# Group-norm statistics re-split around a pivot, with earlier row products, an activation warm-up and lighter chaining at each batch boundary

A Trainium2 kernel in raw Bass, reviewed for correctness before it was run.

## The reference

~~~python
import numpy as np
import jax
import jax.numpy as jnp
def _softmax(x, axis=-1):
    return jax.nn.softmax(x, axis=axis)
def _gelu(x):
    return jax.nn.gelu(x, approximate=True)
def _silu(x):
    return jax.nn.silu(x)
def _sigmoid(x):
    return jax.nn.sigmoid(x)
def _layernorm(x, axis=-1, eps=1e-5):
    m = jnp.mean(x, axis=axis, keepdims=True)
    v = jnp.var(x, axis=axis, keepdims=True)
    return (x - m) / jnp.sqrt(v + eps)
def _scatter_add(tgt, idx, src, axis=0):
    return tgt.at[idx].add(src)
def _segment_sum(src, seg, n):
    return jax.ops.segment_sum(src, seg, n)
kernel_name = 'mk_conv_preact_d1_conv_nhwc256_6165e3'
def setup_inputs(seed: int = 0):
    np.random.seed(seed)
    _w = jnp.asarray
    def _rec_inputs():
        import jax
        import jax.numpy as jnp
        _gk = jax.random.key(seed)
        x = 1.508e-05 + 1 * jax.random.normal(jax.random.fold_in(_gk, 1), (4, 256, 256, 256), jnp.float32)
        return x
    x = _rec_inputs()
    def _L0_conv_setup():
        import jax, jax.numpy as jnp
        import numpy as np
        DB4 = np.array([0.23037781330885523, 0.7148465705525415, 0.6308807679295904, -0.02798376941698385, -0.18703481171888114, 0.030841381835986965, 0.032883011666982945, -0.010597401784997278], dtype=np.float32)
        def _corr_valid(u, f):
            L = f.shape[0]
            B = int(np.prod(u.shape[:-1]))
            out = jax.lax.conv_general_dilated(u.reshape(B, 1, u.shape[-1]), f.reshape(1, 1, L), window_strides=(1,), padding='VALID', dimension_numbers=('NCW', 'OIW', 'NCW'))
            return out.reshape(u.shape[:-1] + (out.shape[-1],))
        def _recon_axis(s, w, h0, h1, axis):
            L = h0.shape[0]
            P = (L - 2) // 2 + 1
            x = jnp.stack([s, w])
            x = jnp.moveaxis(x, axis + 1, -1)
            N = x.shape[-1]
            x = jnp.concatenate([x[..., N - P:], x], axis=-1)[..., 1:]
            up = jnp.stack([jnp.zeros_like(x), x], axis=-1).reshape(x.shape[:-1] + (-1,))
            up = jnp.pad(up, [(0, 0)] * (up.ndim - 1) + [(0, 1)])
            y = _corr_valid(up[0], h0) + _corr_valid(up[1], h1)
            return jnp.moveaxis(y, -1, axis)
        key = jax.random.key(seed)
        x = jax.random.normal(key, (4, 256, 256, 256), dtype=jnp.float32)
        h = jnp.asarray(DB4)
        return {'x': x, 'h': h}
    _L0_conv_all = _L0_conv_setup()
    _L0_conv_in = {k: v for k, v in _L0_conv_all.items() if k in ('h', )}
    del _L0_conv_all
    return {
        "x": x,
        "L0_conv_h": _L0_conv_in["h"],
    }
def reference(x, L0_conv_h):
    import jax
    import jax.numpy as jnp
    def _L0_conv_ref(x, h):
        import jax, jax.numpy as jnp
        import numpy as np
        DB4 = np.array([0.23037781330885523, 0.7148465705525415, 0.6308807679295904, -0.02798376941698385, -0.18703481171888114, 0.030841381835986965, 0.032883011666982945, -0.010597401784997278], dtype=np.float32)
        def _corr_valid(u, f):
            L = f.shape[0]
            B = int(np.prod(u.shape[:-1]))
            out = jax.lax.conv_general_dilated(u.reshape(B, 1, u.shape[-1]), f.reshape(1, 1, L), window_strides=(1,), padding='VALID', dimension_numbers=('NCW', 'OIW', 'NCW'))
            return out.reshape(u.shape[:-1] + (out.shape[-1],))
        def _recon_axis(s, w, h0, h1, axis):
            L = h0.shape[0]
            P = (L - 2) // 2 + 1
            x = jnp.stack([s, w])
            x = jnp.moveaxis(x, axis + 1, -1)
            N = x.shape[-1]
            x = jnp.concatenate([x[..., N - P:], x], axis=-1)[..., 1:]
            up = jnp.stack([jnp.zeros_like(x), x], axis=-1).reshape(x.shape[:-1] + (-1,))
            up = jnp.pad(up, [(0, 0)] * (up.ndim - 1) + [(0, 1)])
            y = _corr_valid(up[0], h0) + _corr_valid(up[1], h1)
            return jnp.moveaxis(y, -1, axis)
        h0 = h[::-1]
        sign = jnp.where(jnp.arange(h.shape[0]) % 2 == 0, -1.0, 1.0).astype(h.dtype)
        h1 = sign * h
        out = x
        for axis in range(1, x.ndim):
            s, w = jnp.split(out, 2, axis=axis)
            out = _recon_axis(s, w, h0, h1, axis)
        return out
    def _gn(v, G=32, eps=1e-5):
        B_, H_, W_, C_ = v.shape
        g = v.reshape(B_, H_, W_, G, C_ // G)
        m = jnp.mean(g, axis=(1, 2, 4), keepdims=True)
        s = jnp.var(g, axis=(1, 2, 4), keepdims=True)
        return ((g - m) / jnp.sqrt(s + eps)).reshape(v.shape)
    def _ln_c(v, eps=1e-6):
        m = jnp.mean(v, axis=-1, keepdims=True)
        s = jnp.var(v, axis=-1, keepdims=True)
        return (v - m) / jnp.sqrt(s + eps)
    def _ln_t(v, eps=1e-5):
        m = jnp.mean(v, axis=-1, keepdims=True)
        s = jnp.var(v, axis=-1, keepdims=True)
        return (v - m) / jnp.sqrt(s + eps)
    def _to_tokens(v):
        B_, H_, W_, C_ = v.shape
        return v.reshape(B_, H_ * W_, C_)
    def _from_tokens(t, like):
        return t.reshape(like.shape)
    x = x + _L0_conv_ref(_gn(x), L0_conv_h)
    return x
_drawn_inputs = setup_inputs
def setup_inputs(seed=0):
    import zlib
    import numpy as np
    out = dict(_drawn_inputs(seed))
    spreads = {}
    factors = {}
    for name, (base, spread) in spreads.items():
        noise = np.random.default_rng([zlib.crc32(name.encode()), seed]).standard_normal(out[name].shape)
        drawn = base * np.exp(spread * noise) if base else spread * noise
        out[name] = jnp.asarray(drawn.astype(out[name].dtype))
    for name, factor in factors.items():
        out[name] = (out[name] * factor).astype(out[name].dtype)
    return out
~~~

## The kernel before

This version passed the check below.

~~~python
from contextlib import ExitStack
import numpy as np
import concourse.bass as bass
from concourse import mybir
P = 128
B, H, W, C = 4, 256, 256, 256
PAIRS = 128
TAPS = 8
GROUPS = 32
GC = C // GROUPS
EPS = 1e-5
CP = 4
CHUNKS = PAIRS // CP
ROWS = 2 * CP
WP = 4
TILES = PAIRS // WP
UNITS = 4
TPU = TILES // UNITS
UW = W // UNITS
HALO = TAPS - 2
N1 = (2 * WP + HALO) * ROWS
NC2 = P + HALO
RING = 8
QS = 4
POS = 32
PIECES = 4
ST_TILES = H * W // (P * POS)
UPB = CHUNKS * UNITS
FREE = 1
SLOTS = 2
SHARE = [0, 5, 5, 5, 5, 4, 4, 4]
USES = [ST_TILES // 2, ST_TILES // 2 - 1]
assert ROWS * W * 2 == P * POS and 2 * ST_TILES == CHUNKS and 2 * UNITS == RING and sum(SHARE) == GROUPS
O_H, O_W = 0, 2 * ROWS
O_C = O_W + 2 * WP + HALO
O_S = O_C + NC2
NCOEF = O_S + 2
F32 = mybir.dt.float32
ALU = mybir.AluOpType
ACT = mybir.ActivationFunctionType
AX = mybir.AxisListType
def tap_table():
    t = np.zeros((P, TAPS, NCOEF), np.float32)
    def put(p, col, high, d):
        if 0 <= d < TAPS:
            if high:
                t[p, TAPS - 1 - d, col] = 1.0 if d % 2 == 0 else -1.0
            else:
                t[p, d, col] = 1.0
    for p in range(P):
        strip, rest = p % 2, p // 2
        hh, hi, wh, wi = rest // 32, rest // 8 % 4, rest // 4 % 2, rest % 4
        for phase in range(2):
            for n in range(ROWS):
                put(p, O_H + phase * ROWS + n, hh, n - 2 * hi + (0 if strip == phase else ROWS))
        for n in range(2 * WP + HALO):
            put(p, O_W + n, wh, n - 2 * wi)
        for n in range(NC2):
            put(p, O_C + n, p // 64, n - 2 * (p % 64))
    for i in range(TAPS):
        t[:, i, O_S] = 1.0
        t[:, i, O_S + 1] = 1.0 if i % 2 else -1.0
    return t
def group_masks():
    m = np.zeros((P, 2, GROUPS), np.float32)
    for ct in range(2):
        for p in range(P):
            c = (0 if p < 64 else 128) + 64 * ct + p % 64
            m[p, ct, c // GC] = 1.0
    return m
def wavelet_preact_kernel(nc, x, h, taps, gmask, out):
    x_rows = x.rearrange("b h w c -> (b h) (w c)")
    out_rows = out.rearrange("b h w c -> (b h) (w c)")
    x_strip = x.rearrange("b h (v t i) c -> i (b h v) t c", v=2, i=WP)
    x_strip_t = x.rearrange("b h (v t i) c -> t (b h v) i c", v=2, i=WP)
    x_stats = x.rearrange("b h w c -> (b h w c)").rearrange("(n p f) -> n p f", p=P, f=POS * C)
    with ExitStack() as ctx:
        def sb(name, shape):
            return ctx.enter_context(nc.sbuf_tensor(name, shape, F32))
        def sem(name):
            return ctx.enter_context(nc.semaphore(name))
        strip = sb("strip", [P, TILES, C])
        stats_in = [sb(f"stats_in{s}", [P, POS * C]) for s in range(2)]
        resid_ahead = sb("resid_ahead", [P, RING * QS * C])
        resid = [sb(f"resid{s}", [P, QS * C]) for s in range(RING)]
        y1 = [[sb(f"y1_{s}{ct}", [P, UW * ROWS]) for ct in range(2)] for s in range(2)]
        records = sb("records", [P, ST_TILES, GROUPS, 6])
        dev = sb("dev", [P, ST_TILES, GROUPS, 2])
        dev2 = sb("dev2", [P, ST_TILES, GROUPS, 2])
        taps_sb = sb("taps_sb", [P, TAPS, NCOEF])
        mask_sb = sb("mask_sb", [P, 2, GROUPS])
        h_sb = sb("h_sb", [P, TAPS])
        coef = [sb(f"coef{s}", [P, NCOEF]) for s in range(2)]
        m_hw = sb("m_hw", [P, 2, N1])
        ones = sb("ones", [P, P])
        part = sb("part", [P, GROUPS])
        gstat = sb("gstat", [P, 2, GROUPS])
        var_sb = sb("var_sb", [P, GROUPS])
        std_sb = sb("std_sb", [P, GROUPS])
        junk = sb("junk", [P, GROUPS])
        chan = sb("chan", [P, 2, 2])
        neg_mr = sb("neg_mr", [P, 2])
        row_sums = sb("row_sums", [P, 2, P])
        mean_lhs = sb("mean_lhs", [P, 2, 2, P])
        m_cr = sb("m_cr", [P, 2, NC2])
        means_w3 = sb("means_w3", [P, 2 * C])
        ps1 = [[ctx.enter_context(nc.psum_tensor(f"ps1_{s}{ct}", [P, 512], F32)) for ct in range(2)] for s in range(2)]
        ps2 = [ctx.enter_context(nc.psum_tensor(f"ps2_{s}", [P, 2, 512], F32)) for s in range(2)]
        consts_loaded = sem("consts_loaded")
        coef_ready = sem("coef_ready")
        dve_chain = sem("dve_chain")
        head_loaded = [sem(f"head_loaded{s}") for s in range(2)]
        last_loaded = [sem(f"last_loaded{s}") for s in range(2)]
        tail_loaded = [sem(f"tail_loaded{s}") for s in range(2)]
        head_used = sem("head_used")
        last_used = sem("last_used")
        stats_loaded = [sem(f"stats_loaded{s}") for s in range(2)]
        stats_used = [sem(f"stats_used{s}") for s in range(2)]
        resid_loaded = [sem(f"resid_loaded{s}") for s in range(RING)]
        ahead_loaded = sem("ahead_loaded")
        ahead_counted = sem("ahead_counted")
        stored = [sem(f"stored{s}") for s in range(RING)]
        hw_done = sem("hw_done")
        y1_ready = sem("y1_ready")
        c_done = sem("c_done")
        centred = sem("centred")
        wrapped = sem("wrapped")
        summed = sem("summed")
        part_ready = sem("part_ready")
        part_summed = sem("part_summed")
        var_ready = sem("var_ready")
        std_ready = sem("std_ready")
        mean_lhs_ready = sem("mean_lhs_ready")
        means_done = sem("means_done")
        norm_ready = sem("norm_ready")
        m_c = coef[1][:, O_C:O_C + NC2]
        HEAD = range(0, 2 * TPU)
        TAIL = range(2 * TPU, TILES - 1)
        LAST = TILES - 1
        block = ctx.enter_context(nc.Block())
        @block.sync
        def _(sp):
            sp.dma_start(taps_sb[:, :, :], taps).then_inc(consts_loaded, 16)
            sp.dma_start(mask_sb[:, :, :], gmask).then_inc(consts_loaded, 16)
            sp.dma_start(h_sb[:, :], h.partition_broadcast(P)).then_inc(consts_loaded, 16)
            for free in [hw_done, head_used, last_used] + stats_used:
                sp.sem_inc(free, FREE)
            def load_stats(tile, s, piece, uses):
                if piece == 0:
                    sp.wait_ge(stats_used[s], uses)
                n = POS * C // PIECES
                sp.dma_start(stats_in[s][:, piece * n:(piece + 1) * n],
                             x_stats[bass.ds(tile, 1), :, piece * n:(piece + 1) * n].rearrange("o p f -> (o p) f")
                             ).then_inc(stats_loaded[s], 16)
            def load_ahead(b, quarter):
                for s in range(2 * quarter, 2 * quarter + 2):
                    j, u = divmod(s, UNITS)
                    n = QS * C
                    sp.dma_start(resid_ahead[:, s * n:(s + 1) * n],
                                 x_rows[bass.ds(b * H + j * ROWS, ROWS), u * UW * C:(u + 1) * UW * C]
                                 .rearrange("h (w f) -> w h f", w=16)).then_inc(ahead_loaded, 16)
            with sp.Fori(0, USES[1]) as i:
                for s in range(2):
                    for piece in range(PIECES):
                        load_stats(i * 2 + (s + 1), s, piece, i + FREE)
            for piece in range(PIECES):
                load_stats(ST_TILES - 1, 0, piece, USES[1] + FREE)
            for quarter in range(4):
                load_ahead(0, quarter)
            for piece in range(2):
                load_stats(ST_TILES + 1, 0, piece, USES[0] + FREE)
            def load_tiles(row, half, tiles, done):
                for hh in range(2):
                    for wi in range(WP):
                        p0 = hh * 64 + wi * 2 + half
                        sp.dma_start(strip[p0:p0 + 57:8, tiles.start:tiles.stop, :],
                                     x_strip[wi, bass.ds((row + hh * PAIRS) * 2, ROWS), tiles.start:tiles.stop, :]
                                     ).then_inc(done[half], 16)
            def load_last(row, half):
                for hh in range(2):
                    p0 = hh * 64 + half
                    sp.dma_start(strip[p0:p0 + 63:2, LAST, :],
                                 x_strip_t[LAST, bass.ds((row + hh * PAIRS) * 2, ROWS), :, :]
                                 ).then_inc(last_loaded[half], 16)
            def four_chunks(b, i, start=False, end=False):
                before = b * H + (PAIRS - CP)
                for c in range(4):
                    pair, j = divmod(c, 2)
                    row = b * H + i * (4 * CP) + c * CP
                    def load_resid(u):
                        if start and pair == 0:
                            return
                        s = j * UNITS + u
                        sp.wait_ge(stored[s], b * (8 * CHUNKS) + i * 32 + pair * 16)
                        src = x_rows[bass.ds(b * H + i * (4 * ROWS) + c * ROWS, ROWS), u * UW * C:(u + 1) * UW * C]
                        sp.dma_start(resid[s][:, :], src.rearrange("h (w f) -> w h f", w=16)
                                     ).then_inc(resid_loaded[s], 16)
                    def load_piece(half):
                        last = isinstance(b, int) and b == B - 1
                        following = not (isinstance(b, int) and b == B - 2)
                        if last:
                            return
                        if end and c in (1, 2):
                            if c == 1 and half == 0:
                                sp.wait_ge(centred, b * UPB + RING)
                            load_ahead(b + 1, 2 * (c - 1) + half)
                        elif j == 0:
                            load_stats(b * ST_TILES + i * 2 + (ST_TILES + pair + 1), pair, 2 + half, None)
                        elif not end or following:
                            uses = b * USES[1 - pair] + i + (USES[1 - pair] + pair + FREE)
                            load_stats(b * ST_TILES + i * 2 + (ST_TILES + pair + 2), 1 - pair, half, uses)
                    for u in range(2):
                        load_resid(u)
                    sp.wait_ge(head_used, b * CHUNKS + i * 4 + (c + FREE))
                    if start and c == 0:
                        load_tiles(before, 1, HEAD, head_loaded)
                    load_tiles(row, j, HEAD, head_loaded)
                    load_piece(0)
                    load_resid(2)
                    sp.wait_ge(last_used, b * CHUNKS + i * 4 + (c + FREE))
                    if start and c == 0:
                        load_last(before, 1)
                    load_last(row, j)
                    load_resid(3)
                    sp.wait_ge(hw_done, b * (2 * UPB) + i * (8 * UNITS) + (c * 2 * UNITS + FREE))
                    if start and c == 0:
                        load_tiles(before, 1, TAIL, tail_loaded)
                    load_tiles(row, j, TAIL, tail_loaded)
                    load_piece(1)
            def batch(b):
                four_chunks(b, 0, start=True)
                with sp.Fori(1, CHUNKS // 4 - 1) as i:
                    four_chunks(b, i)
                four_chunks(b, CHUNKS // 4 - 1, end=True)
            with sp.Fori(0, B - 2) as b:
                batch(b)
            batch(B - 2)
            batch(B - 1)
        @block.gpsimd
        def _(pool):
            def centre(s, b, kk):
                out = resid[s][:, :]
                if isinstance(kk, int) and kk == 0:
                    pool.wait_ge(ahead_loaded, (b + 1) * (16 * RING))
                    if not (isinstance(b, int) and b == 0):
                        pool.wait_ge(stored[s], b * (8 * CHUNKS))
                    src = resid_ahead[:, s * QS * C:(s + 1) * QS * C]
                else:
                    pool.wait_ge(resid_loaded[s], b * (8 * (CHUNKS - 2)) + kk * 16)
                    src = out
                o3, i3 = (v.rearrange("p (n f) -> p n f", n=2) for v in (out, src))
                m3 = means_w3[:, :].rearrange("p (n f) -> p n f", n=1).broadcast_to([P, 2, 2 * C])
                nc.gpsimd.tensor_tensor(o3, i3, m3, ALU.add).then_inc(centred, 1)
            def store(s, b, kk):
                j, u = divmod(s, UNITS)
                pool.wait_ge(summed, b * (2 * UPB) + kk * (2 * RING) + (2 * s + 2 + SLOTS))
                dst = out_rows[bass.ds(b * H + kk * (2 * ROWS) + j * ROWS, ROWS), u * UW * C:(u + 1) * UW * C]
                pool.dma_start(dst.rearrange("h (w f) -> w h f", w=16), resid[s][:, :]).then_inc(stored[s], 16)
            def pair_steps(b, kk):
                for s in range(RING):
                    if s < UNITS:
                        centre(s + UNITS, b, kk)
                    elif not (isinstance(kk, int) and kk == CHUNKS // 2 - 1):
                        centre(s - UNITS, b, kk + 1)
                    store(s, b, kk)
            def batch(b):
                pool.wait_ge(norm_ready, b + 1)
                for s in range(UNITS):
                    centre(s, b, 0)
                pair_steps(b, 0)
                with pool.Fori(1, CHUNKS // 2 - 1) as kk:
                    pair_steps(b, kk)
                pair_steps(b, CHUNKS // 2 - 1)
            batch(0)
            with pool.Fori(1, B) as b:
                batch(b)
            for s in range(RING):
                pool.wait_ge(stored[s], 16 * B * CHUNKS // 2)
        @block.tensor
        def _(pe):
            pe.wait_ge(coef_ready, 1)
            def rows_width(j, b, kk):
                phase, u = divmod(j, UNITS)
                first = u * TPU
                full = [(t, 0, N1, (t - first) * 2 * WP * ROWS) for t in range(first, first + TPU - 1)]
                edge = (first + TPU - 1, 0, 2 * WP * ROWS, (TPU - 1) * 2 * WP * ROWS)
                halo = ((first - 1) % TILES, 2 * WP * ROWS, N1, 0)
                def product(ct, what, start, stop):
                    t, a, z, at = what
                    return nc.tensor.matmul(ps1[j % 2][ct][:, at:at + z - a], strip[:, t, ct * P:(ct + 1) * P],
                                            m_hw[:, phase, a:z], start=start, stop=stop, skip_group_check=True)
                even = b * (CHUNKS // 2) + kk + 1
                odd = b * (CHUNKS // 2 + 1) + kk + (1 if phase == 0 else 2)
                def strips_in(loaded, per_strip):
                    if phase == 0:
                        pe.wait_ge(loaded[0], even * per_strip)
                    pe.wait_ge(loaded[1], odd * per_strip)
                if u == 0:
                    strips_in(head_loaded, 16 * 2 * WP)
                elif u == 2:
                    strips_in(tail_loaded, 16 * 2 * WP)
                if u == 0:
                    for ct in range(2):
                        for n, what in enumerate(full + [edge]):
                            product(ct, what, n == 0, False)
                    strips_in(last_loaded, 32)
                    for ct in range(2):
                        product(ct, halo, False, True).then_inc(hw_done, 1)
                    return
                lead, rest = (halo, full + [edge]) if u < 3 else (edge, [halo] + full)
                for ct in range(2):
                    mm = product(ct, lead, True, False)
                if u == 2:
                    mm.then_inc(head_used, 1)
                if u == 3:
                    mm.then_inc(last_used, 1)
                for ct in range(2):
                    for n, what in enumerate(rest):
                        mm = product(ct, what, False, n == len(rest) - 1)
                    mm.then_inc(hw_done, 1)
            def channel_product(o, data, m):
                nc.tensor.matmul(o[:, 0:NC2], data[0], m[0], start=True, stop=False, skip_group_check=True)
                return nc.tensor.matmul(o[:, P:P + NC2], data[1], m[1], start=False, stop=True, skip_group_check=True)
            def channels(j, b, kk):
                if j == 0:
                    pe.wait_ge(norm_ready, b + 1)
                pe.wait_ge(y1_ready, b * (2 * UPB) + kk * (2 * RING) + (2 * j + 2))
                for half in range(SLOTS):
                    pe.wait_ge(summed, b * (2 * UPB) + kk * (2 * RING) + (2 * j + half + 1))
                    for n in range(2):
                        q = 2 * half + n
                        mm = channel_product(ps2[half][:, n, :],
                                             [y1[j % 2][ct][:, q * P:(q + 1) * P] for ct in range(2)],
                                             [m_cr[:, ct, :] for ct in range(2)])
                    mm.then_inc(c_done, 1)
            with pe.Fori(0, B) as b:
                rows_width(0, b, 0)
                pe.wait_ge(summed, b * (2 * UPB) + SLOTS)
                for n in range(2):
                    pe.wait_ge(part_ready, b * 2 + (n + 1))
                    nc.tensor.matmul(ps2[0][:, 0, n * GROUPS:(n + 1) * GROUPS], ones[:, :], part[:, :], start=True, stop=True
                                     ).then_inc(part_summed, 1)
                pe.wait_ge(mean_lhs_ready, b + 1)
                for a in range(2):
                    mm = channel_product(ps2[1][:, a, :], [mean_lhs[:, ct, a, :] for ct in range(2)], [m_c, m_c])
                mm.then_inc(means_done, 1)
                with pe.Fori(0, CHUNKS // 2 - 1) as kk:
                    for j in range(RING):
                        if j < RING - 1:
                            rows_width(j + 1, b, kk)
                        else:
                            rows_width(0, b, kk + 1)
                        channels(j, b, kk)
                for j in range(RING):
                    if j < RING - 1:
                        rows_width(j + 1, b, CHUNKS // 2 - 1)
                    channels(j, b, CHUNKS // 2 - 1)
        @block.scalar
        def _(act):
            with act.Fori(0, B) as b:
                act.wait_ge(var_ready, b + 1)
                nc.scalar.activation(std_sb[:, :], var_sb[:, :], ACT.Sqrt).then_inc(std_ready, 1)
                with act.Fori(0, CHUNKS // 2) as kk:
                    for j in range(RING):
                        for ct in range(2):
                            act.wait_ge(hw_done, b * (2 * UPB) + kk * (2 * RING) + (2 * j + ct + 1 + FREE))
                            for z in range(2):
                                src = ps1[j % 2][ct][64 * z:64 * z + 64, :]
                                dst = y1[j % 2][z][64 * ct:64 * ct + 64, :]
                                last = nc.scalar.activation(dst.rearrange("p (q w h) -> p q w h", q=QS, h=ROWS),
                                                            src.rearrange("p (w q h) -> p q w h", q=QS, h=ROWS),
                                                            ACT.Copy)
                            last.then_inc(y1_ready, 1)
        @block.vector
        def _(dve):
            count = [0]
            def link(ins):
                count[0] += 1
                ins.then_inc(dve_chain, 1)
                dve.wait_ge(dve_chain, count[0])
            dve.wait_ge(consts_loaded, 48)
            link(nc.vector.memset(ones[:, :], 1.0 / (2 * ST_TILES * P)))
            link(nc.vector.tensor_scalar(coef[0][:, :], taps_sb[:, 0, :], h_sb[:, 0:1], None, ALU.mult))
            for i in range(1, TAPS):
                link(nc.vector.scalar_tensor_tensor(out=coef[i % 2][:, :], in0=taps_sb[:, i, :], scalar=h_sb[:, i:i + 1],
                                                    in1=coef[(i + 1) % 2][:, :], op0=ALU.mult, op1=ALU.add))
            NW = 2 * WP + HALO
            for phase in range(2):
                a_w = coef[1][:, O_W:O_W + NW].rearrange("p (w o) -> p w o", o=1).broadcast_to([P, NW, ROWS])
                a_h = coef[1][:, O_H + phase * ROWS:O_H + (phase + 1) * ROWS].rearrange("p (o h) -> p o h", o=1
                                                                                        ).broadcast_to([P, NW, ROWS])
                link(nc.vector.tensor_tensor(m_hw[:, phase, :].rearrange("p (w h) -> p w h", h=ROWS), a_w, a_h, ALU.mult))
            for a in range(2):
                for e in range(2):
                    link(nc.vector.tensor_scalar(row_sums[:, a, e:P:2], ones[:, 0:P // 2], float(2 * ST_TILES * P),
                                                 coef[1][:, O_S + e:O_S + e + 1], ALU.mult, ALU.mult))
                link(nc.vector.tensor_scalar(row_sums[:, a, :], row_sums[:, a, :], coef[1][:, O_S + a:O_S + a + 1],
                                             None, ALU.mult))
            SETUP = count[0]
            nc.vector.memset(junk[:, :], 0.0).then_inc(coef_ready, 1)
            nc.vector.memset(dev[:, 0, 0, :], 0.0).then_inc(summed, SLOTS)
            def group_stats(s, k, g0, g1, loads, last):
                source = [*stats_in, resid_ahead][s]
                if g0 == 0:
                    dve.wait_ge(ahead_loaded if s == 2 else stats_loaded[s], loads)
                view = source[:, :].rearrange("p (s c) -> p s c", c=C)
                for g in range(g0, g1):
                    ins = nc.vector.bn_stats(records[:, bass.ds(k, 1), g, :].rearrange("p o f -> p (o f)"),
                                             view[:, :, g * GC:(g + 1) * GC])
                if last:
                    ins.then_inc(ahead_counted if s == 2 else stats_used[s], 1)
            def finish_stats(b):
                n = [0]
                CHAIN = 18
                def link(ins):
                    n[0] += 1
                    ins.then_inc(dve_chain, 1)
                    dve.wait_ge(dve_chain, b * CHAIN + (SETUP + n[0]))
                for s in range(2):
                    dve.wait_ge(stats_used[s], b * USES[s] + (USES[s] + FREE))
                dve.wait_ge(ahead_counted, b + 1)
                rec = records[:, :, :, :].rearrange("p k g (s r) -> p r k g s", r=3)
                means, sq = rec[:, 1], rec[:, 2]
                nc.vector.tensor_reduce(part[:, :], means.rearrange("p k g s -> p g k s"), AX.XY, ALU.add
                                        ).then_inc(part_ready, 1)
                dve.wait_ge(part_summed, b * 2 + 1)
                link(nc.vector.tensor_copy(gstat[:, 0, :], ps2[0][:, 0, 0:GROUPS]))
                mean_b = gstat[:, 0:1, :].rearrange("p o (g e) -> p o g e", e=1).broadcast_to([P, ST_TILES, GROUPS, 2])
                link(nc.vector.tensor_tensor(dev[:, :, :, :], means, mean_b, ALU.subtract))
                d1, d2 = (v[:, :, :, :].rearrange("p k g s -> p (k g s)") for v in (dev, dev2))
                link(nc.vector.scalar_tensor_tensor(out=d2, in0=d1, scalar=float(POS * GC // 2), in1=d1,
                                                    op0=ALU.mult, op1=ALU.mult))
                link(nc.vector.tensor_tensor(dev[:, :, :, :], dev2[:, :, :, :], sq, ALU.add))
                nc.vector.tensor_reduce(part[:, :], dev[:, :, :, :].rearrange("p k g s -> p g k s"), AX.XY, ALU.add
                                        ).then_inc(part_ready, 1)
                dve.wait_ge(part_summed, b * 2 + 2)
                nc.vector.tensor_scalar(var_sb[:, :], ps2[0][:, 0, GROUPS:2 * GROUPS], 2.0 / (POS * GC), EPS,
                                        ALU.mult, ALU.add).then_inc(var_ready, 1)
                dve.wait_ge(std_ready, b + 1)
                r0, vr, r = std_sb[:, :], junk[:, :], gstat[:, 1, :]
                link(nc.vector.reciprocal(r0, std_sb[:, :]))
                link(nc.vector.tensor_tensor(vr, var_sb[:, :], r0, ALU.mult))
                link(nc.vector.tensor_tensor(vr, vr, r0, ALU.mult))
                link(nc.vector.tensor_scalar(vr, vr, -0.5, 1.5, ALU.mult, ALU.add))
                link(nc.vector.tensor_tensor(r, r0, vr, ALU.mult))
                for ct in range(2):
                    for v in range(2):
                        link(nc.vector.tensor_tensor_reduce(junk[:, :], gstat[:, v, :], mask_sb[:, ct, :], 1.0, 0.0,
                                                            ALU.mult, ALU.add, chan[:, ct, v:v + 1]))
                    link(nc.vector.scalar_tensor_tensor(out=neg_mr[:, ct:ct + 1], in0=chan[:, ct, 0:1], scalar=-1.0,
                                                        in1=chan[:, ct, 1:2], op0=ALU.mult, op1=ALU.mult))
                    for a in range(2):
                        ins = nc.vector.tensor_scalar(mean_lhs[:, ct, a, :], row_sums[:, a, :], neg_mr[:, ct:ct + 1],
                                                      None, ALU.mult)
                    link(nc.vector.tensor_scalar(m_cr[:, ct, :], m_c, chan[:, ct, 1:2], None, ALU.mult))
                nc.vector.memset(junk[:, 1:2], 0.0).then_inc(mean_lhs_ready, 1)
                dve.wait_ge(means_done, b + 1)
                w3 = means_w3[:, :].rearrange("p (a c) -> p a c", c=C)
                link(nc.vector.tensor_copy(w3, ps2[1][:, :, 0:C]))
                nc.vector.tensor_tensor(w3[:, :, 0:HALO], ps2[1][:, :, C:C + HALO], w3[:, :, 0:HALO], ALU.add
                                        ).then_inc(norm_ready, 1)
                assert n[0] == CHAIN
            with dve.Fori(0, USES[1]) as i:
                for s in range(2):
                    group_stats(s, i * 2 + s, 0, GROUPS, i * (16 * PIECES) + 16 * PIECES, True)
            group_stats(0, ST_TILES - 2, 0, GROUPS, USES[0] * 16 * PIECES, True)
            group_stats(2, ST_TILES - 1, 0, GROUPS, 16 * RING, True)
            def two_pairs(b, i, end=False):
                for unit in range(2 * RING):
                    pair, s = divmod(unit, RING)
                    dve.wait_ge(centred, b * UPB + i * (2 * RING) + (unit + 1))
                    for half in range(SLOTS):
                        r = resid[s][:, half * 2 * C:(half + 1) * 2 * C].rearrange("p (q c) -> p q c", c=C)
                        halves = b * (2 * UPB) + i * (4 * RING) + (2 * unit + half + 1)
                        dve.wait_ge(c_done, halves)
                        nc.vector.tensor_tensor(r[:, :, 0:HALO], ps2[half][:, :, C:C + HALO], r[:, :, 0:HALO], ALU.add
                                                ).then_inc(wrapped, 1)
                        dve.wait_ge(wrapped, halves)
                        nc.vector.tensor_tensor(r, ps2[half][:, :, 0:C], r, ALU.add).then_inc(summed, 1)
                    if not (isinstance(b, int) and b == B - 1) and SHARE[s]:
                        g0 = sum(SHARE[:s])
                        if end and pair == 1:
                            group_stats(2, ST_TILES - 1, g0, g0 + SHARE[s], (b + 2) * (16 * RING), s == RING - 1)
                        else:
                            group_stats(pair, i * 2 + pair, g0, g0 + SHARE[s],
                                        b * (16 * PIECES * USES[pair]) + i * (16 * PIECES)
                                        + 16 * PIECES * (USES[pair] + 1), s == RING - 1)
            def batch(b):
                finish_stats(b)
                with dve.Fori(0, CHUNKS // 4 - 1) as i:
                    two_pairs(b, i)
                two_pairs(b, CHUNKS // 4 - 1, end=True)
            with dve.Fori(0, B - 1) as b:
                batch(b)
            batch(B - 1)
def kernel(**inputs):
    import numpy as _np
    import concourse.bacc as _bacc
    from concourse import mybir as _mybir
    from concourse.bass_utils import run_bass_kernel_spmd as _run
    nc = _bacc.Bacc("TRN2", target_bir_lowering=False, num_devices=1)
    arrays, args = {}, []
    host = {"x": inputs["x"], "L0_conv_h": inputs["L0_conv_h"], "taps": tap_table(), "gmask": group_masks()}
    for name, a in host.items():
        a = _np.ascontiguousarray(a)
        arrays[f"in_{name}_dram"] = a
        args.append(nc.dram_tensor(f"in_{name}_dram", a.shape, _mybir.dt.from_np(a.dtype), kind="ExternalInput").ap())
    args.append(nc.dram_tensor("out_0_dram", (B, H, W, C), _mybir.dt.from_np(_np.dtype("float32")),
                               kind="ExternalOutput").ap())
    wavelet_preact_kernel(nc, *args)
    r = _run(nc, [arrays], core_ids=[0])
    return r.results[0]["out_0_dram"]
~~~

## The change

The change shortens the serial stretch between batches. Fifteen of the sixteen statistics tiles are reduced early around a per-partition pivot (`gather_stats`), interleaved with the last output units, so `finish_stats` only folds in the last tile and corrects the moments with a shift. TensorE computes `rows_width(1, b, 0)` while VectorE finishes the statistics, and ScalarE issues a dummy Sqrt early. Several waits are dropped by giving the small steps their own scratch buffers and by attaching signals to the producing instructions.

~~~diff
--- before.py
+++ after.py
@@ -27,9 +27,9 @@
 ST_TILES = H * W // (P * POS)
 UPB = CHUNKS * UNITS
 FREE = 1
 SLOTS = 2
-SHARE = [0, 5, 5, 5, 5, 4, 4, 4]
+SHARE = [0, 5, 5, 5, 5, 5, 5, 2]
 USES = [ST_TILES // 2, ST_TILES // 2 - 1]
 assert ROWS * W * 2 == P * POS and 2 * ST_TILES == CHUNKS and 2 * UNITS == RING and sum(SHARE) == GROUPS
 O_H, O_W = 0, 2 * ROWS
 O_C = O_W + 2 * WP + HALO
@@ -84,10 +84,17 @@
         resid_ahead = sb("resid_ahead", [P, RING * QS * C])
         resid = [sb(f"resid{s}", [P, QS * C]) for s in range(RING)]
         y1 = [[sb(f"y1_{s}{ct}", [P, UW * ROWS]) for ct in range(2)] for s in range(2)]
         records = sb("records", [P, ST_TILES, GROUPS, 6])
-        dev = sb("dev", [P, ST_TILES, GROUPS, 2])
-        dev2 = sb("dev2", [P, ST_TILES, GROUPS, 2])
+        pivot = sb("pivot", [P, GROUPS])
+        dev = sb("dev", [P, ST_TILES - 1, GROUPS, 2])
+        dev2 = sb("dev2", [P, ST_TILES - 1, GROUPS, 2])
+        dev_last = sb("dev_last", [P, 2, GROUPS, 2])
+        moments = sb("moments", [P, 2, GROUPS])
+        moments_last = sb("moments_last", [P, 2, GROUPS])
+        twice = sb("twice", [P, GROUPS])
+        shift = sb("shift", [P, GROUPS])
+        cross = sb("cross", [P, GROUPS])
         taps_sb = sb("taps_sb", [P, TAPS, NCOEF])
         mask_sb = sb("mask_sb", [P, 2, GROUPS])
         h_sb = sb("h_sb", [P, TAPS])
         coef = [sb(f"coef{s}", [P, NCOEF]) for s in range(2)]
@@ -96,9 +103,12 @@
         part = sb("part", [P, GROUPS])
         gstat = sb("gstat", [P, 2, GROUPS])
         var_sb = sb("var_sb", [P, GROUPS])
         std_sb = sb("std_sb", [P, GROUPS])
-        junk = sb("junk", [P, GROUPS])
+        newton = sb("newton", [P, GROUPS])
+        picked = sb("picked", [P, 4, GROUPS])
+        warm = sb("warm", [P, 1])
+        signal = sb("signal", [P, 4])
         chan = sb("chan", [P, 2, 2])
         neg_mr = sb("neg_mr", [P, 2])
         row_sums = sb("row_sums", [P, 2, P])
         mean_lhs = sb("mean_lhs", [P, 2, 2, P])
@@ -332,33 +342,36 @@
                         mm = channel_product(ps2[half][:, n, :],
                                              [y1[j % 2][ct][:, q * P:(q + 1) * P] for ct in range(2)],
                                              [m_cr[:, ct, :] for ct in range(2)])
                     mm.then_inc(c_done, 1)
+            def pair_steps(b, kk, skip=0):
+                for j in range(RING):
+                    if skip <= j < RING - 1:
+                        rows_width(j + 1, b, kk)
+                    elif j == RING - 1 and not (isinstance(kk, int) and kk == CHUNKS // 2 - 1):
+                        rows_width(0, b, kk + 1)
+                    channels(j, b, kk)
             with pe.Fori(0, B) as b:
                 rows_width(0, b, 0)
                 pe.wait_ge(summed, b * (2 * UPB) + SLOTS)
                 for n in range(2):
                     pe.wait_ge(part_ready, b * 2 + (n + 1))
                     nc.tensor.matmul(ps2[0][:, 0, n * GROUPS:(n + 1) * GROUPS], ones[:, :], part[:, :], start=True, stop=True
                                      ).then_inc(part_summed, 1)
+                rows_width(1, b, 0)
                 pe.wait_ge(mean_lhs_ready, b + 1)
                 for a in range(2):
                     mm = channel_product(ps2[1][:, a, :], [mean_lhs[:, ct, a, :] for ct in range(2)], [m_c, m_c])
                 mm.then_inc(means_done, 1)
-                with pe.Fori(0, CHUNKS // 2 - 1) as kk:
-                    for j in range(RING):
-                        if j < RING - 1:
-                            rows_width(j + 1, b, kk)
-                        else:
-                            rows_width(0, b, kk + 1)
-                        channels(j, b, kk)
-                for j in range(RING):
-                    if j < RING - 1:
-                        rows_width(j + 1, b, CHUNKS // 2 - 1)
-                    channels(j, b, CHUNKS // 2 - 1)
+                pair_steps(b, 0, skip=1)
+                with pe.Fori(1, CHUNKS // 2 - 1) as kk:
+                    pair_steps(b, kk)
+                pair_steps(b, CHUNKS // 2 - 1)
         @block.scalar
         def _(act):
+            act.wait_ge(coef_ready, 1)
             with act.Fori(0, B) as b:
+                nc.scalar.activation(warm[:, :], ones[:, 0:1], ACT.Sqrt)
                 act.wait_ge(var_ready, b + 1)
                 nc.scalar.activation(std_sb[:, :], var_sb[:, :], ACT.Sqrt).then_inc(std_ready, 1)
                 with act.Fori(0, CHUNKS // 2) as kk:
                     for j in range(RING):
@@ -396,10 +409,10 @@
                                                  coef[1][:, O_S + e:O_S + e + 1], ALU.mult, ALU.mult))
                 link(nc.vector.tensor_scalar(row_sums[:, a, :], row_sums[:, a, :], coef[1][:, O_S + a:O_S + a + 1],
                                              None, ALU.mult))
             SETUP = count[0]
-            nc.vector.memset(junk[:, :], 0.0).then_inc(coef_ready, 1)
-            nc.vector.memset(dev[:, 0, 0, :], 0.0).then_inc(summed, SLOTS)
+            nc.vector.memset(signal[:, 0:1], 0.0).then_inc(coef_ready, 1)
+            nc.vector.memset(signal[:, 1:2], 0.0).then_inc(summed, SLOTS)
             def group_stats(s, k, g0, g1, loads, last):
                 source = [*stats_in, resid_ahead][s]
                 if g0 == 0:
                     dve.wait_ge(ahead_loaded if s == 2 else stats_loaded[s], loads)
@@ -408,63 +421,98 @@
                     ins = nc.vector.bn_stats(records[:, bass.ds(k, 1), g, :].rearrange("p o f -> p (o f)"),
                                              view[:, :, g * GC:(g + 1) * GC])
                 if last:
                     ins.then_inc(ahead_counted if s == 2 else stats_used[s], 1)
+            GATHER, FINISH = 5, 19
+            RECORDS = 2 * ST_TILES
+            PER_RECORD = float(POS * GC // 2)
+            flat = "p k g s -> p (k g s)"
+            def gather_stats(b, step):
+                n = b * (GATHER + FINISH) + (SETUP + step)
+                rec = records[:, 0:ST_TILES - 1, :, :].rearrange("p k g (s r) -> p r k g s", r=3)
+                if step == 0:
+                    for s in range(2):
+                        dve.wait_ge(stats_used[s], b * USES[s] + (USES[s] + FREE))
+                    ins = nc.vector.tensor_copy(pivot[:, :], records[:, 0, :, 1])
+                elif step == 1:
+                    piv = pivot[:, :].rearrange("p (o g e) -> p o g e", o=1, e=1).broadcast_to([P, ST_TILES - 1, GROUPS, 2])
+                    ins = nc.vector.tensor_tensor(dev[:, :, :, :], rec[:, 1], piv, ALU.subtract)
+                elif step == 2:
+                    d = dev[:, :, :, :].rearrange(flat)
+                    ins = nc.vector.scalar_tensor_tensor(out=dev2[:, :, :, :].rearrange(flat), in0=d, scalar=PER_RECORD,
+                                                         in1=d, op0=ALU.mult, op1=ALU.mult)
+                elif step == 3:
+                    nc.vector.tensor_reduce(moments[:, 0, :], dev[:, :, :, :].rearrange("p k g s -> p g k s"),
+                                            AX.XY, ALU.add)
+                    ins = nc.vector.tensor_tensor(dev2[:, :, :, :], dev2[:, :, :, :], rec[:, 2], ALU.add)
+                elif step == 4:
+                    ins = nc.vector.tensor_reduce(moments[:, 1, :], dev2[:, :, :, :].rearrange("p k g s -> p g k s"),
+                                                  AX.XY, ALU.add)
+                ins.then_inc(dve_chain, 1)
+                dve.wait_ge(dve_chain, n + 1)
             def finish_stats(b):
                 n = [0]
-                CHAIN = 18
                 def link(ins):
                     n[0] += 1
                     ins.then_inc(dve_chain, 1)
-                    dve.wait_ge(dve_chain, b * CHAIN + (SETUP + n[0]))
-                for s in range(2):
-                    dve.wait_ge(stats_used[s], b * USES[s] + (USES[s] + FREE))
+                    dve.wait_ge(dve_chain, b * (GATHER + FINISH) + (SETUP + GATHER + n[0]))
                 dve.wait_ge(ahead_counted, b + 1)
-                rec = records[:, :, :, :].rearrange("p k g (s r) -> p r k g s", r=3)
-                means, sq = rec[:, 1], rec[:, 2]
-                nc.vector.tensor_reduce(part[:, :], means.rearrange("p k g s -> p g k s"), AX.XY, ALU.add
-                                        ).then_inc(part_ready, 1)
+                rec = records[:, ST_TILES - 1, :, :].rearrange("p g (s r) -> p r g s", r=3)
+                piv = pivot[:, :].rearrange("p (g e) -> p g e", e=1).broadcast_to([P, GROUPS, 2])
+                d, q = (dev_last[:, v].rearrange("p g s -> p (g s)") for v in range(2))
+                link(nc.vector.tensor_tensor(dev_last[:, 0], rec[:, 1], piv, ALU.subtract))
+                link(nc.vector.scalar_tensor_tensor(out=q, in0=d, scalar=PER_RECORD, in1=d, op0=ALU.mult, op1=ALU.mult))
+                link(nc.vector.tensor_tensor(dev_last[:, 1], dev_last[:, 1], rec[:, 2], ALU.add))
+                link(nc.vector.tensor_reduce(moments_last[:, :, :], dev_last[:, :, :, :], AX.X, ALU.add))
+                link(nc.vector.tensor_tensor(moments[:, :, :], moments[:, :, :], moments_last[:, :, :], ALU.add))
+                nc.vector.scalar_tensor_tensor(out=part[:, :], in0=pivot[:, :], scalar=float(RECORDS), in1=moments[:, 0, :],
+                                               op0=ALU.mult, op1=ALU.add).then_inc(part_ready, 1)
+                link(nc.vector.tensor_scalar(twice[:, :], moments[:, 0, :], -2.0, None, ALU.mult))
                 dve.wait_ge(part_summed, b * 2 + 1)
+                link(nc.vector.tensor_tensor(shift[:, :], ps2[0][:, 0, 0:GROUPS], pivot[:, :], ALU.subtract))
+                link(nc.vector.scalar_tensor_tensor(out=cross[:, :], in0=shift[:, :], scalar=float(RECORDS),
+                                                    in1=twice[:, :], op0=ALU.mult, op1=ALU.add))
+                link(nc.vector.tensor_tensor(cross[:, :], cross[:, :], shift[:, :], ALU.mult))
+                nc.vector.scalar_tensor_tensor(out=part[:, :], in0=cross[:, :], scalar=PER_RECORD, in1=moments[:, 1, :],
+                                               op0=ALU.mult, op1=ALU.add).then_inc(part_ready, 1)
                 link(nc.vector.tensor_copy(gstat[:, 0, :], ps2[0][:, 0, 0:GROUPS]))
-                mean_b = gstat[:, 0:1, :].rearrange("p o (g e) -> p o g e", e=1).broadcast_to([P, ST_TILES, GROUPS, 2])
-                link(nc.vector.tensor_tensor(dev[:, :, :, :], means, mean_b, ALU.subtract))
-                d1, d2 = (v[:, :, :, :].rearrange("p k g s -> p (k g s)") for v in (dev, dev2))
-                link(nc.vector.scalar_tensor_tensor(out=d2, in0=d1, scalar=float(POS * GC // 2), in1=d1,
-                                                    op0=ALU.mult, op1=ALU.mult))
-                link(nc.vector.tensor_tensor(dev[:, :, :, :], dev2[:, :, :, :], sq, ALU.add))
-                nc.vector.tensor_reduce(part[:, :], dev[:, :, :, :].rearrange("p k g s -> p g k s"), AX.XY, ALU.add
-                                        ).then_inc(part_ready, 1)
                 dve.wait_ge(part_summed, b * 2 + 2)
-                nc.vector.tensor_scalar(var_sb[:, :], ps2[0][:, 0, GROUPS:2 * GROUPS], 2.0 / (POS * GC), EPS,
+                nc.vector.tensor_scalar(var_sb[:, :], ps2[0][:, 0, GROUPS:2 * GROUPS], 1.0 / PER_RECORD, EPS,
                                         ALU.mult, ALU.add).then_inc(var_ready, 1)
                 dve.wait_ge(std_ready, b + 1)
-                r0, vr, r = std_sb[:, :], junk[:, :], gstat[:, 1, :]
+                r0, vr, r = std_sb[:, :], newton[:, :], gstat[:, 1, :]
                 link(nc.vector.reciprocal(r0, std_sb[:, :]))
                 link(nc.vector.tensor_tensor(vr, var_sb[:, :], r0, ALU.mult))
                 link(nc.vector.tensor_tensor(vr, vr, r0, ALU.mult))
                 link(nc.vector.tensor_scalar(vr, vr, -0.5, 1.5, ALU.mult, ALU.add))
                 link(nc.vector.tensor_tensor(r, r0, vr, ALU.mult))
                 for ct in range(2):
                     for v in range(2):
-                        link(nc.vector.tensor_tensor_reduce(junk[:, :], gstat[:, v, :], mask_sb[:, ct, :], 1.0, 0.0,
-                                                            ALU.mult, ALU.add, chan[:, ct, v:v + 1]))
-                    link(nc.vector.scalar_tensor_tensor(out=neg_mr[:, ct:ct + 1], in0=chan[:, ct, 0:1], scalar=-1.0,
-                                                        in1=chan[:, ct, 1:2], op0=ALU.mult, op1=ALU.mult))
+                        ins = nc.vector.tensor_tensor_reduce(picked[:, 2 * ct + v, :], gstat[:, v, :], mask_sb[:, ct, :],
+                                                             1.0, 0.0, ALU.mult, ALU.add, chan[:, v, ct:ct + 1])
+                link(ins)
+                link(nc.vector.scalar_tensor_tensor(out=neg_mr[:, :], in0=chan[:, 0, :], scalar=-1.0, in1=chan[:, 1, :],
+                                                    op0=ALU.mult, op1=ALU.mult))
+                for ct in range(2):
                     for a in range(2):
                         ins = nc.vector.tensor_scalar(mean_lhs[:, ct, a, :], row_sums[:, a, :], neg_mr[:, ct:ct + 1],
                                                       None, ALU.mult)
-                    link(nc.vector.tensor_scalar(m_cr[:, ct, :], m_c, chan[:, ct, 1:2], None, ALU.mult))
-                nc.vector.memset(junk[:, 1:2], 0.0).then_inc(mean_lhs_ready, 1)
+                ins.then_inc(mean_lhs_ready, 1)
+                for ct in range(2):
+                    ins = nc.vector.tensor_scalar(m_cr[:, ct, :], m_c, chan[:, 1, ct:ct + 1], None, ALU.mult)
+                link(ins)
                 dve.wait_ge(means_done, b + 1)
                 w3 = means_w3[:, :].rearrange("p (a c) -> p a c", c=C)
                 link(nc.vector.tensor_copy(w3, ps2[1][:, :, 0:C]))
                 nc.vector.tensor_tensor(w3[:, :, 0:HALO], ps2[1][:, :, C:C + HALO], w3[:, :, 0:HALO], ALU.add
                                         ).then_inc(norm_ready, 1)
-                assert n[0] == CHAIN
+                assert n[0] == FINISH, n
             with dve.Fori(0, USES[1]) as i:
                 for s in range(2):
                     group_stats(s, i * 2 + s, 0, GROUPS, i * (16 * PIECES) + 16 * PIECES, True)
             group_stats(0, ST_TILES - 2, 0, GROUPS, USES[0] * 16 * PIECES, True)
+            for step in range(GATHER):
+                gather_stats(0, step)
             group_stats(2, ST_TILES - 1, 0, GROUPS, 16 * RING, True)
             def two_pairs(b, i, end=False):
                 for unit in range(2 * RING):
                     pair, s = divmod(unit, RING)
@@ -476,9 +524,13 @@
                         nc.vector.tensor_tensor(r[:, :, 0:HALO], ps2[half][:, :, C:C + HALO], r[:, :, 0:HALO], ALU.add
                                                 ).then_inc(wrapped, 1)
                         dve.wait_ge(wrapped, halves)
                         nc.vector.tensor_tensor(r, ps2[half][:, :, 0:C], r, ALU.add).then_inc(summed, 1)
-                    if not (isinstance(b, int) and b == B - 1) and SHARE[s]:
+                    if isinstance(b, int) and b == B - 1:
+                        continue
+                    if end and pair == 1 and s < GATHER:
+                        gather_stats(b + 1, s)
+                    if SHARE[s]:
                         g0 = sum(SHARE[:s])
                         if end and pair == 1:
                             group_stats(2, ST_TILES - 1, g0, g0 + SHARE[s], (b + 2) * (16 * RING), s == RING - 1)
                         else:
~~~

## The check

The check is the build for the chip, then a run in the instruction-level simulator with its race detector on. The run must end, and the outputs must be finite and agree with the reference within bounds. The ways it can end:

A. it passes
B. a data race: two accesses to the same memory (SBUF, PSUM or DRAM) that nothing orders, a PSUM bank conflict among them
C. a semaphore race: a wait that different increments can meet, or an increment or clear that is not ordered with a wait and can change what the wait sees
D. deadlock or hang: instructions wait on each other for ever, whether the build finds the cycle, the simulator stops, or the run times out
E. NaN or inf turns up in an output or on the way
F. wrong values: finite, but they differ from the reference by more than the check allows
G. a read of memory that was never written or still holds another tile's data, or an access out of bounds
H. the build refuses the kernel: no space, an operand or instruction that the hardware rules do not allow, or a check of the builder such as low-precision accumulation
I. the chip stops the program with an error

## The review, before the run

**PSUM bank 0 of `ps2[0]`, the riskiest place.** Both statistics matmuls write `ps2[0][:, 0, n * GROUPS:(n + 1) * GROUPS]`: columns 0:32, then 32:64, of one 2 KiB bank on all quadrants. The second waits only for `part_ready, b * 2 + 2`.

In the old code, `tensor_copy(gstat[:, 0, :], ps2[0][:, 0, 0:GROUPS])` ran and was linked before the second `part` was produced. VectorE had therefore left the bank before TensorE could write it again.

The new order is:
- `shift` reads the bank and is linked, which is safe.
- `cross` is computed and linked twice.
- The second `part` carries `.then_inc(part_ready, 1)`.
- Only then comes `link(nc.vector.tensor_copy(gstat[:, 0, :], ps2[0][:, 0, 0:GROUPS]))`.

The increment releases the matmul into columns 32:64 while the copy is just starting on columns 0:32. The wait on `part_summed, b * 2 + 2` stands after the copy, so it orders only later reads. Nothing makes the matmul wait for the copy.

The bytes are disjoint, but the bank and quadrants are the same. The Trainium skill's PSUM page says a TensorE write and a VectorE read there collide even at disjoint columns, and that guarding must be by bank. The other PSUM traffic respects this: `ps1` has a bank per buffer, and the two banks of each `ps2` half are handed over by `c_done` and `summed`. This pair recurs in all four batches. A byte-only detector would miss it.

**dve_chain counts.** `gather_stats` increments once per step, 5 in all. `finish_stats` links 6 times up to `twice`, 3 for shift and cross, 1 copy, 5 Newton, 1 picks, 1 `neg_mr`, 1 `m_cr`, 1 `w3`. That is 19 = `FINISH`. The base `b * 24 + SETUP` matches in the prologue and in each `b + 1` call.

**Gather timing.** At the end of a batch, tile 14 closes at pair 0, s = 7, and step 0 follows at pair 1, s = 0. `stats_used[0]` is then 1 + 8(b+2), and `stats_used[1]` is 1 + 7(b+2). Both equal the thresholds. Tile 15 goes to a separate slice of `records`. `SHARE` sums to 32, and the wait at `g0 == 0` still fires at s = 1.

**TensorE reorder.** `rows_width(1, b, 0)` writes `ps1[1]`, whose last user, j = 7 of the previous batch, was covered by `y1_ready` in `channels`. It uses head tiles already awaited at u = 0. `skip=1` avoids a repeat, and 0, 1..14, 15 covers all 16 pairs. `hw_done` still gains 256 per batch. No wait cycle appears: ScalarE waits for `var_ready`, which does not depend on the later products.

**Moved signals.** `mean_lhs_ready` is on the last of four in-order writes. `m_cr` is now written after it, but `channels` reads it behind `norm_ready`. The previous batch's readers finished before the last `c_done`.

**part.** The second write follows `part_summed >= b * 2 + 1`, so the first matmul has finished reading it.

**Warm-up.** `ones` is complete before `coef_ready`, and ScalarE now waits for it. `warm` has no reader.

**Layouts and initialisation.** `chan` is consistently indexed `[v, ct]`. Every new buffer that is read is written first. The fifteen-tile access patterns mirror the old sixteen-tile ones.

**Numerics.** With d = mean − pivot, the sum is 128(Σd² − 2·shift·Σd + 32·shift²) + Σsq, the right correction. The scale 1/128 equals the old 2/256. Record means are small, so cancellation is mild.

**Space.** SBUF rises by about 1.5 KiB to roughly 209,400 bytes per partition, below about 212,800.

Chances: A 21, B 68, C 2, D 3, E 1, F 2, G 1, H 1, I 1.

Forecast: B

## The result

The version failed with a data race.

~~~text
PsumBankConflict: PSUM bank conflict (core 0): PE WRITE(ps2_0) and the earlier DVE READ(ps2_0) both use PSUM bank 4, partitions 0-31, and nothing orders them: the earlier instruction is DVE instruction #549 and engine PE is only synchronized with DVE instructions through #548. Two engines may not access one 2048-byte PSUM bank within the same 32-partition quadrant at the same time, reads included and whether or not their bytes overlap (here partitions 0-127 on DVE and 0-127 on PE): the bank is one single-ported RAM per partition and the hardware does not arbitrate. On trn2 the NEFF runs to completion and NRT reports TRAINIUM_NC_ERROR_TYPE_PSUM_COLLISION (NRT_EXEC_COMPLETED_WITH_ERR, code 1004), a colliding read can return corrupted data and a colliding Activation or DVE write is mostly dropped; measured for every pairing of a PE write, an Activation read or write and a DVE read or write in one block, clean across quadrants and across banks. Order the two with a semaphore wait, or put them on different banks. (neuron-cc's scheduler fences such pairs, in a pass concourse does not run; Tile serializes the accesses to each PSUM bank.)
Prior Instruction I-5654 : DVE TensorCopy out=[dt.float32@gstat_set:[[64, 128], [1, 32]]] in=[dt.float32@ps2_0_set:[[1024, 128], [1, 32]]]  update:S[dve_chain]++1
Current Instruction I-4029 :  PE Matmult wait:S[part_ready]>=R[PE_tmp_4026] out=[dt.float32@ps2_0_set+32:[[1024, 128], [1, 32]]] in=[dt.float32@part_set:[[32, 128], [1, 32]], dt.float32@ones_set:[[128, 128], [1, 128]]] start_tensor_calc=True stop_tensor_calc=True tile_size=(128, 128) tile_position=(0, 0)  update:S[part_summed]++1
~~~

## The repair

A later version passed the same check. Against the failing version:

~~~diff
--- before.py
+++ after.py
@@ -422,7 +422,7 @@
                                              view[:, :, g * GC:(g + 1) * GC])
                 if last:
                     ins.then_inc(ahead_counted if s == 2 else stats_used[s], 1)
-            GATHER, FINISH = 5, 19
+            GATHER, FINISH = 5, 18
             RECORDS = 2 * ST_TILES
             PER_RECORD = float(POS * GC // 2)
             flat = "p k g s -> p (k g s)"
@@ -468,13 +468,13 @@
                                                op0=ALU.mult, op1=ALU.add).then_inc(part_ready, 1)
                 link(nc.vector.tensor_scalar(twice[:, :], moments[:, 0, :], -2.0, None, ALU.mult))
                 dve.wait_ge(part_summed, b * 2 + 1)
+                nc.vector.tensor_copy(gstat[:, 0, :], ps2[0][:, 0, 0:GROUPS])
                 link(nc.vector.tensor_tensor(shift[:, :], ps2[0][:, 0, 0:GROUPS], pivot[:, :], ALU.subtract))
                 link(nc.vector.scalar_tensor_tensor(out=cross[:, :], in0=shift[:, :], scalar=float(RECORDS),
                                                     in1=twice[:, :], op0=ALU.mult, op1=ALU.add))
                 link(nc.vector.tensor_tensor(cross[:, :], cross[:, :], shift[:, :], ALU.mult))
                 nc.vector.scalar_tensor_tensor(out=part[:, :], in0=cross[:, :], scalar=PER_RECORD, in1=moments[:, 1, :],
                                                op0=ALU.mult, op1=ALU.add).then_inc(part_ready, 1)
-                link(nc.vector.tensor_copy(gstat[:, 0, :], ps2[0][:, 0, 0:GROUPS]))
                 dve.wait_ge(part_summed, b * 2 + 2)
                 nc.vector.tensor_scalar(var_sb[:, :], ps2[0][:, 0, GROUPS:2 * GROUPS], 1.0 / PER_RECORD, EPS,
                                         ALU.mult, ALU.add).then_inc(var_ready, 1)
~~~

## Which parts matter

Each of these was run through the same check:

- only the part of the repair at lines 425 to 425 (from `GATHER, FINISH = 5, 19`) of the failing version: was refused by the build ("AssertionError: [19] /   line 387, in wavelet_preact_kernel: @block.vector /   line 546, in _: batch(b)")
- only the part of the repair at lines 471 to 471 (from `link(nc.vector.tensor_tensor(shift[:, :], ps2[0][:, 0, 0:GROUPS], pivo`) of the failing version: failed with a data race, as before
- only the part of the repair at lines 477 to 477 (from `link(nc.vector.tensor_copy(gstat[:, 0, :], ps2[0][:, 0, 0:GROUPS]))`) of the failing version: was refused by the build ("AssertionError: [18] /   line 387, in wavelet_preact_kernel: @block.vector /   line 545, in _: batch(b)")
- the repair without its part at lines 425 to 425 (from `GATHER, FINISH = 5, 19`) of the failing version: was refused by the build ("AssertionError: [18] /   line 387, in wavelet_preact_kernel: @block.vector /   line 546, in _: batch(b)")
- the repair without its part at lines 471 to 471 (from `link(nc.vector.tensor_tensor(shift[:, :], ps2[0][:, 0, 0:GROUPS], pivo`) of the failing version: read memory that it had not written, or went out of bounds ("RuntimeError: Attempt to read data for sbuf tensor gstat (id: 40) accessed memory that's uninitialized")
- the repair without its part at lines 477 to 477 (from `link(nc.vector.tensor_copy(gstat[:, 0, :], ps2[0][:, 0, 0:GROUPS]))`) of the failing version: was refused by the build ("AssertionError: [19] /   line 387, in wavelet_preact_kernel: @block.vector /   line 547, in _: batch(b)")

## Why

The fault is the order of two VectorE lines in `finish_stats`. The second write of `part` ends in `.then_inc(part_ready, 1)`. The next line is `link(nc.vector.tensor_copy(gstat[:, 0, :], ps2[0][:, 0, 0:GROUPS]))`.

On TensorE, the n = 1 matmul writes `ps2[0][:, 0, n * GROUPS:(n + 1) * GROUPS]`, which is columns 32 to 63. Its gate is `pe.wait_ge(part_ready, b * 2 + (n + 1))`. The write of `part` meets that wait before the copy of columns 0 to 31 has finished, or even started. The 64 columns are 256 bytes of one 2048-byte bank, so both instructions use that bank on every partition.

The message gives the same picture. The earlier access is the `TensorCopy` into `gstat`, DVE instruction #549. TensorE is known to follow VectorE only "through #548", and the code places the second write of `part` directly before the copy. The output `ps2_0_set+32` identifies the n = 1 matmul. Bank 4 fits four one-bank `ps1` tensors declared ahead of `ps2_0`.

The wait `dve.wait_ge(part_summed, b * 2 + 2)` does not help. It makes VectorE wait for TensorE, and it stands after the copy. The `link` on the copy makes only VectorE wait for it.

In the old code the copy was the first reader after `part_summed, b * 2 + 1`. It was linked before anything led to the second `part`, so the same increment covered it. The new code gave that first position to `shift` and left the copy behind the signal.

The repair has three parts:

- The new line before `shift`, `nc.vector.tensor_copy(gstat[:, 0, :], ps2[0][:, 0, 0:GROUPS])`, puts the read after the first matmul's signal. It also precedes the linked `shift`, the two linked `cross` steps and the `part_ready` increment. Dropping this part gives an uninitialised read of `gstat`, because nothing then writes its mean half.
- Deleting the old copy removes the conflicting read. With only the new copy added, the run "failed with a data race, as before", since the late read was still there. So the deletion removes the race, and the added line keeps the data.
- `GATHER, FINISH = 5, 18` is bookkeeping. The moved copy has no `link`, so 18 links remain, and every partial version whose count and constant disagree stopped at the assertion. The constant matters beyond the assertion: `FINISH` is in the stride `b * (GATHER + FINISH)` of the `dve_chain` waits. With 18 links and a stride of 24, the waits from b = 1 on would ask for more than had been added. That hang was not run, because the assertion comes first.

This is a cure rather than a silenced check: the bank is read before the signal that lets TensorE write it. The unlinked copy is covered by the in-order VectorE queue and by the links after it, and the full repair passed.

A smaller edit should also work: move the linked copy, unchanged, directly above the second write of `part` and keep `FINISH` at 19. Not run.

The pivot arithmetic, `gather_stats`, the early `rows_width(1, b, 0)`, the Sqrt warm-up, the new `SHARE` and the split scratch buffers have no part in the fault. The repair leaves them all as they were.

The evidence does not settle how far the copy and the matmul would overlap in time.

## On a chip

Yes, if the two overlap in time: the Trainium skill's PSUM page reports that a TensorE write and a VectorE read of one bank and quadrant raise `PSUM_COLLISION` even at disjoint columns, and that colliding readers mostly get wrong data, with fewer wrong elements for smaller reads such as this one. By the code, that data is the group mean in `gstat`, which feeds `neg_mr` and so every later mean correction of the batch. That the two overlap on a given run is not shown, although the matmul is released just as the copy is due to issue.

## The review in hindsight

The forecast was right, and so was the cause. The deciding step was to ask which semaphore value releases the second statistics matmul and which VectorE reads of that bank come after that increment: "The increment releases the matmul into columns 32:64 while the copy is just starting on columns 0:32."

Two further steps made it firm. The review saw that `part_summed, b * 2 + 2` "orders only later reads", so the wait beside the copy gives no protection. It also judged by bank and quadrant instead of by bytes, where disjoint columns would have looked harmless. Comparing with the old position of the copy showed that an ordering had been lost.

Its count of 19 links agrees with the runs: the build's assertion passed on the failing version, and removing the copy alone gave 18. It left 21 for a pass and remarked that "A byte-only detector would miss it"; the detector here works by bank and quadrant.

## What to carry to other kernels

When a change moves work across a signal, list every PSUM read or write that now follows the increment, and ask whether the engine released by it accesses the same bank and quadrant. Disjoint columns are no protection, and a wait that the reading engine makes after that increment does not hold back the write it released. Where a chain of waits uses a counted stride, as `dve_chain` does here, adding or dropping one link means changing the constant too.
